# A change to a kernel

A Trainium2 kernel in raw Bass. Each change is traced through the code before it is run; then its result is given, and at the end why.

## The inputs

From the reference program:

~~~python
kernel_name = 'mk_xattn_ffn_d1_seqx_r8_4f8848'
~~~

The reference program's inputs, by name, type and shape:

~~~text
x: float32 [4, 256, 256]
ctx_1024: float32 [4, 256, 128]
L0_xattn_in_proj_w: float32 [256, 128]
L0_xattn_conv_w: float32 [256, 4]
L0_xattn_conv_b: float32 [256]
L0_xattn_x_proj_w: float32 [40, 256]
L0_xattn_dt_proj_w: float32 [256, 8]
L0_xattn_dt_proj_b: float32 [256]
L0_xattn_A_log: float32 [256, 16]
L0_xattn_D: float32 [256]
L0_ffn_sw1: float32 [2, 256, 176]
L0_ffn_sb1: float32 [2, 176]
L0_ffn_sw2: float32 [2, 176, 256]
L0_ffn_sb2: float32 [2, 256]
L0_ffn_rw1: float32 [32, 256, 176]
L0_ffn_rb1: float32 [32, 176]
L0_ffn_rw2: float32 [32, 176, 256]
L0_ffn_rb2: float32 [32, 256]
L0_ffn_router_w: float32 [256, 32]
L0_ffn_router_b: float32 [32]
~~~

## The kernel

This version passes the check below.

~~~python
from contextlib import ExitStack
import concourse.bass as bass
from concourse import mybir
F32 = mybir.dt.float32
F32R = mybir.dt.float32r
BF16 = mybir.dt.bfloat16
ALU = mybir.AluOpType
ACT = mybir.ActivationFunctionType
AX = mybir.AxisListType
P = 128
B, L, DX = 4, 256, 256
DC_IN = 128
KD = DX // P
NS, DR, KC = 16, 8, 4
NR, NSH, HID, TOPK = 32, 2, 176, 6
NT_S = -(-NSH * HID // P)
NT_R = NR * HID // P
NT = NT_S + NT_R
PAIRS = [[0, 1], [2]] + [[t, t + 1] for t in range(NT_S, NT, 2)]
NP = len(PAIRS)
NPR = NT_R // 2
NC = NS // 2
NBC = 3 * 2 * NS
NXA = NBC + DR
EPS = 1e-5
LOWEST = -3.0e38
HUGE = 3.0e38
WCH = 4
NW = -(-NT // WCH)
PAR = {}
_at = 0
for _name, _n in (("win", DX), ("cw", KD * KC), ("cb", KD), ("xall", KD * NXA), ("dtw", DX), ("dtb", KD),
                  ("alog", KD * NS), ("dd", KD), ("rw", KD * NR), ("rb", NR), ("b1", NT), ("ident", P)):
    PAR[_name] = (_at, _at + _n)
    _at += _n
NPAR = _at
NPAR_EARLY = PAR["cb"][1]
TURN_AT = 1
SKEW = 3
RING = 6
B2_AT = 4
UNITS = []
for _c in range(NC):
    UNITS += [(("B", _c), 2 * _c), (("C", _c), 2 * _c + 1)]
    for _k in range(KD):
        _u = 2 * _c + _k
        UNITS += [(("decay", _c, _k), max(_u - 1, 0)), (("bu", _c, _k), _u), (("scan", _c, _k), _u),
                  (("prod", _c, _k), _u), (("fold", _c, _k), _u)]
ZGATE = [("stats", 2), ("rs1", 3), ("nb1", 4), ("zz", 5), ("ez1", 6), ("ez2", 7), ("ez3", 8), ("zmul", 10)]
BACK = [("yfold", 16), ("x1", 17), ("mean", 18), ("centre", 19), ("var", 20), ("r2", 20), ("norm", 20), ("logits", 21),
        ("xh", 21), ("xl", 21), ("top", 21), ("ex", 22), ("gates", 22)]
THIS = UNITS + ZGATE + BACK
NEXT = [("xin", 14), ("cv0", 15), ("taps", 16), ("econv", 17), ("uclip", 17), ("usig", 18), ("u", 19), ("xall", 20),
        ("dtl", 21), ("split", 21), ("dt", 21), ("sp", 22), ("delta", 23)]
BEHIND = ("mean", "logits", "xall", "dt")
HEAD = [(n, 0) for n in ("xin", "cv0", "taps", "econv", "uclip", "usig", "u", "xall", "dtl", "dt", "split", "sp", "delta")]
for _c in range(NC):
    HEAD += [(("B", _c), 0)]
    HEAD += [(("decay", _c, _k), 0) for _k in range(KD)] + [(("bu", _c, _k), 0) for _k in range(KD)]
    HEAD += [(n, 0) for n in ((), ("stats",), ("rs1", "nb1"), ("zz",), ("ez1",), ("ez2",), ("ez3",), ("zmul",))[_c]]
    HEAD += [(("scan", _c, _k), 0) for _k in range(KD)]
    HEAD += [(("C", _c), 0)] + [(("prod", _c, _k), 0) for _k in range(KD)] + [(("piece", _c), 0)]
    HEAD += [(("sum", _c - 1), 0)] if _c else []
HEAD += [("rest", 0), ("xin", 1), ("cv0", 1), (("sum", NC - 1), 0), ("x1", 0), ("taps", 1), ("mean", 0), ("centre", 0),
         ("econv", 1), ("uclip", 1), ("usig", 1), ("var", 0), ("r2", 0), ("norm", 0), ("u", 1), ("xh", 0), ("logits", 0),
         ("xl", 0), ("top", 0), ("ex", 0), ("gates", 0)]
OPEN = [[("xall", 1), ("dtl", 1), ("split", 1)], [("dt", 1), ("sp", 1), ("delta", 1)],
        [(n, 1) for q in range(SKEW) for n, at in THIS if at == q]]
SPLIT = []
BIG = 2.0 ** 63
def xattn_ffn_kernel(nc: bass.Bass, xT_d, xr_d, ctx_d, par_d, small_d, w1_d, w2_d, selg_d, selbc_d, out_d):
    ctx = ExitStack()
    with ctx:
        def sb(name, shape, dt=F32):
            return ctx.enter_context(nc.sbuf_tensor(name, shape, dt))
        def ps(name, shape, dt=F32):
            return ctx.enter_context(nc.psum_tensor(name, shape, dt))
        def sem(name):
            return ctx.enter_context(nc.semaphore(name))
        xr = sb("xr", [P, B, KD, DX])
        ctxT = sb("ctxT", [P, B, L])
        par = sb("par", [P, NPAR])
        small = sb("small", [NR + NSH, DX])
        w1h = sb("w1h", [P, NT, KD * P], F32R)
        w1l = sb("w1l", [P, NT, KD * P], F32R)
        w2 = sb("w2", [P, RING, 2, DX])
        w2l = sb("w2l", [P, 4, 2, DX], F32R)
        w2h = sb("w2h", [P, 4, 2, DX], F32R)
        selg = sb("selg", [3 * NR, NT_R, P], BF16)
        selbc = sb("selbc", [3 * 2 * NS, 2 * NS], BF16)
        def pv(name):
            return par[:, PAR[name][0]:PAR[name][1]]
        win, cb, dtb, dd, rb, b1, ident = (pv(n) for n in ("win", "cb", "dtb", "dd", "rb", "b1", "ident"))
        xall = pv("xall").rearrange("p (k m) -> p k m", k=KD)
        cw = pv("cw").rearrange("p (k m) -> p k m", k=KD)
        rw = pv("rw").rearrange("p (k m) -> p k m", k=KD)
        dtw = pv("dtw")[NBC:NXA, :]
        b2x = small[:]
        identb = sb("identb", [P, P], BF16)
        meanw = sb("meanw", [P, P])
        aneg = sb("aneg", [P, KD * NS])
        epsc = sb("epsc", [P, 1])
        st6 = sb("st6", [P, KD, 6])
        mv = sb("mv", [P, KD, 2])
        rs1 = sb("rs1", [P, KD])
        nb1 = sb("nb1", [P, KD])
        cv = sb("cv", [P, KD, L])
        e1 = sb("e1", [P, KD, L])
        rec = sb("rec", [P, KD, L])
        u = sb("u", [P, KD, L])
        bcs = sb("bcs", [96, L], BF16)
        delta = sb("delta", [P, KD, L])
        du = sb("du", [P, KD, L])
        sz = sb("sz", [P, KD, L])
        dA = sb("dA", [P, KD, 2 * L])
        bu = sb("bu", [P, KD, 2 * L])
        pr = sb("pr", [P, KD, 2 * L])
        ya = sb("ya", [P, KD, 2 * L])
        x1 = sb("x1", [P, 2, KD, L])
        bcr, bcm, dtl = bu[0:96, 0, 0:L], bu[0:96, 1, 0:L // 2].bitcast(BF16), rec[NBC:NXA, 0, :]
        v, sp, ez = rec, e1, cv
        y = pr[:, :, 0:L]
        xc, xs, sq = ya[:, :, 0:L], ya[:, :, L:2 * L], y
        r2, n1, n2 = pr[:, 0, L:2 * L], pr[:, 1, L:2 * L], pr[:, 0, 0:L]
        xh = sb("xh", [P, 2, KD, L], F32R)
        xl = sb("xl", [P, 2, KD, L], F32R)
        lg = sb("lg", [P, 2, NR + 2])
        m8 = sb("m8", [P, 2, 8])
        nm = sb("nm", [P, 2])
        sink = sb("sink", [P, 1])
        rep = sb("rep", [P, 2, NR + 2])
        ex = sb("ex", [P, 2, NR])
        mask = sb("mask", [P, 2, NR])
        em = sb("em", [P, 2, NR])
        sm = sb("sm", [P, 2])
        rsm = sb("rsm", [P, 2])
        g34 = sb("g34", [P, 2, NR + NSH])
        gr = sb("gr", [P, 2, NR])
        g3 = sb("g3", [P, 2, 3, NR], BF16)
        gst = sb("gst", [3 * NR, L], BF16)
        gT = sb("gT", [NR + NSH, L])
        stage = sb("stage", [P, 2, WCH * KD * P])
        hg = stage[:].rearrange("p h (a b l) -> p (h a) b l", a=2, b=2)
        hh = sb("hh", [P, 4, 2, L], F32R)
        hl = sb("hl", [P, 4, 2, L], F32R)
        z = [ps(f"z{i}", [P, 2, L]) for i in range(2)]
        gb = [ps(f"gb{i}", [P, 2, L]) for i in range(2)]
        acc = ps("acc", [P, KD, L])
        bb = ps("bb", [P, 2, L])
        cc = ps("cc", [P, 2, L])
        misc = ps("misc", [P, 2, L])
        miscb = misc[:].rearrange("p a b -> p (a b)").bitcast(BF16)
        ld_early = sem("ld_early")
        ld_ctx, ld_par, ld_xr, ld_xT, ld_sel, ld_selg = (sem(n) for n in
                                                         ("ld_ctx", "ld_par", "ld_xr", "ld_xT", "ld_sel", "ld_selg"))
        ld_w1 = [sem(f"ld_w1_{i}") for i in range(2)]
        ld_w2 = [sem(f"ld_w2_{i}") for i in range(RING)]
        w1h_done, w1l_done = sem("w1h_done"), sem("w1l_done")
        dve_front_step, dve_z_step, dve_back_step, dve_router_step = (sem(n) for n in ("dve_front_step", "dve_z_step",
                                                                                        "dve_back_step",
                                                                                        "dve_router_step"))
        act_front_step, act_z_step = sem("act_front_step"), sem("act_z_step")
        aexp_done, aneg_done, const_done = sem("aexp_done"), sem("aneg_done"), sem("const_done")
        names = ["xin_done", "conv_done", "econv_done", "u_done", "xall_done", "dtl_done", "bcs_done", "dt_done",
                 "v_done", "sp_done", "delta_done", "zz_done", "ez_done", "zmul_done", "b_ready", "c_ready", "bu_done", "da_ready",
                 "scan_done", "prod_done", "y_folded", "x1_done", "xs_done", "mean_done", "sq_done", "var_done", "r2_done",
                 "xh_done", "xl_done", "logits_done", "nm_done", "ex_done", "g3_done", "turned", "gates_done",
                 "z_ready", "relu_done", "hg_done", "ot_done", "stored", "lnvar_done", "aggr_done", "rs1_done", "nb1_done",
                 "cv0_done", "y_added", "uclip_done", "usig_done", "gb_ready", "hh_done", "hl_done", "w2h_done", "w2l_done",
                 "l2_done"]
        S = {n: sem(n) for n in names}
        block = ctx.enter_context(nc.Block())
        def wait_w2(eng, b, p):
            eng.wait_ge(ld_w2[p % RING], b * (16 * NP // RING) + 16 * (p // RING + 1))
        class Steps:
            def __init__(self, eng, s, per):
                self.eng, self.s, self.n, self.per, self.base = eng, s, per, per, 0
            def start(self, b):
                assert self.n == self.per, self.n
                self.n, self.base = 0, b * self.per
            def did(self, ins):
                ins.then_inc(self.s, 1)
                self.n += 1
            def wait(self):
                self.eng.wait_ge(self.s, self.base + self.n)
            def then(self, ins):
                self.did(ins)
                self.wait()
        def run(eng, pair, step):
            def beside(b, p, this=True, later=True):
                return ([(n, b + 1) for n, at in THIS if this and at == p] +
                        [(n, b + 2) for n, at in NEXT if later and at == p])
            for name, b in HEAD:
                step(name, b)
            for p in range(SKEW):
                pair(0, p, OPEN[p])
            with eng.Fori(0, B - 2) as i:
                for p in range(SKEW, NP):
                    pair(i, p, beside(i, p))
                for p in range(SKEW):
                    pair(i + 1, p, beside(i + 1, p))
            for p in range(SKEW, NP):
                pair(B - 2, p, beside(B - 2, p, later=False))
            for p in range(SKEW):
                pair(B - 1, p, [])
            for p in range(SKEW, NP):
                pair(B - 1, p, [])
        def before(b, p, d):
            return (b, p - d) if p >= d else (b - 1, p - d + NP)
        def exists(b, p, d):
            return not (type(b) is int and b == 0 and p < d)
        def split(b, p):
            return p in SPLIT or (type(b) is int and b == B - 1)
        def nth_split(b, p):
            return b * len(SPLIT) + sum(split(b, q) for q in range(p + 1))
        def first(b):
            return type(b) is int and b == 0
        def products(b, c):
            return (pr, ya)[c % 2] if first(b) else (pr if c else ya)
        @block.sync
        def _(eng):
            eng.dma_start(par[:, 0:NPAR_EARLY], par_d[:, 0:NPAR_EARLY]).then_inc(ld_early, 16)
            eng.dma_start(ctxT[:, 0], ctx_d[:, 0]).then_inc(ld_early, 16)
            eng.dma_start(xr[:, 0], xr_d[:, 0]).then_inc(ld_xr, 16)
            eng.dma_start(par[:, NPAR_EARLY:], par_d[:, NPAR_EARLY:]).then_inc(ld_par, 16)
            eng.dma_start(small[:], small_d).then_inc(ld_par, 16)
            eng.dma_start(selbc[:], selbc_d).then_inc(ld_sel, 16)
            for b in range(2):
                eng.dma_start(x1[:, b], xT_d[:, :, b, :]).then_inc(ld_xT, 16)
            for i in range(NW):
                a, e = i * WCH, min(NT, (i + 1) * WCH)
                if i >= 2:
                    eng.wait_ge(w1l_done, i - 1)
                if i == 4:
                    eng.dma_start(ctxT[:, 1:], ctx_d[:, 1:]).then_inc(ld_ctx, 16)
                eng.dma_start(stage[:, i % 2, 0:(e - a) * KD * P].rearrange("p (t m) -> p t m", m=KD * P),
                              w1_d[:, a:e, :]).then_inc(ld_w1[i % 2], 16)
            eng.dma_start(selg[:], selg_d).then_inc(ld_selg, 16)
            def load_w2(p):
                t, n = PAIRS[p][0], len(PAIRS[p])
                eng.dma_start(w2[:, p % RING, 0:n, :], w2_d[:, t:t + n, :]).then_inc(ld_w2[p % RING], 16)
            for p in range(RING):
                load_w2(p)
            eng.dma_start(xr[:, 1:], xr_d[:, 1:]).then_inc(ld_xr, 16)
            def store(b):
                eng.wait_ge(S["ot_done"], b + 2)
                eng.dma_start(out_d[:, :, b, :], x1[:, b % 2]).then_inc(S["stored"], 16)
            def next_w2(b, p):
                eng.wait_ge(S["l2_done"], b * NP + p + 1)
                load_w2((p + RING) % NP)
            def next_x(b):
                eng.wait_ge(S["stored"], 16 * b + 16)
                eng.dma_start(x1[:, (b + 1) % 2], xT_d[:, :, b + 1, :]).then_inc(ld_xT, 16)
            for p in range(NP):
                next_w2(0, p)
            store(0)
            with eng.Fori(1, B - 1) as i:
                for p in range(NP):
                    if p == 2:
                        next_x(i)
                    next_w2(i, p)
                store(i)
            for p in range(NP - RING):
                next_w2(B - 1, p)
            store(B - 1)
            eng.wait_ge(S["stored"], 16 * (B + 1))
        def xin(b):
            return bb if type(b) is int and b < 2 else misc
        @block.tensor
        def _(pe):
            def sum_states(c):
                for k in range(KD):
                    for j in range(2):
                        if j == 0:
                            pe.wait_ge(S["prod_done"], c * KD + k + 1)
                        mm = pe.matmul(acc[:, k, :], ident, (pr, ya)[c % 2][:, k, j * L:(j + 1) * L],
                                       start=c + k + j == 0, stop=c == NC - 1 and j == 1, skip_group_check=True)
                mm.then_inc(S["y_added"], 1)
            def step(name, b):
                if name[0] == "B":
                    c = name[1]
                    if c:
                        pe.wait_ge(S["bu_done"], (b * NC + c) * KD)
                    else:
                        if first(b):
                            pe.wait_ge(ld_sel, 16)
                        pe.wait_ge(S["bcs_done"], b + 1)
                        pe.wait_ge(S["sp_done"], b + 1)
                    for j in range(2):
                        mm = pe.matmul(bb[:, j, :], selbc[:, 2 * c + j:2 * c + j + 1].broadcast_to([96, P]), bcs[:],
                                       start=True, stop=True)
                    mm.then_inc(S["b_ready"], 1)
                elif name[0] == "C":
                    c = name[1]
                    if c:
                        pe.wait_ge(S["prod_done"], (b * NC + c) * KD)
                    for j in range(2):
                        n = NS + 2 * c + j
                        mm = pe.matmul(cc[:, j, :], selbc[:, n:n + 1].broadcast_to([96, P]), bcs[:],
                                       start=True, stop=True)
                    mm.then_inc(S["c_ready"], 1)
                elif name[0] == "sum":
                    sum_states(name[1])
                elif name == "xin":
                    if first(b):
                        pe.wait_ge(ld_early, 32)
                    else:
                        pe.wait_ge(ld_ctx, 16)
                        pe.wait_ge(S["bu_done"], NC * KD)
                    for k in range(KD):
                        mm = pe.matmul(xin(b)[:, k, :], win[:, k * P:(k + 1) * P], ctxT[:, b, :], start=True, stop=True)
                    mm.then_inc(S["xin_done"], 1)
                elif name == "xall":
                    if first(b):
                        pe.wait_ge(ld_par, 32)
                    pe.wait_ge(S["u_done"], b + 1)
                    for k in range(KD):
                        mm = pe.matmul(cc[0:NXA, 0, :], xall[:, k, :], u[:, k, :], start=k == 0, stop=k == KD - 1)
                    mm.then_inc(S["xall_done"], 1)
                elif name == "dt":
                    pe.wait_ge(S["dtl_done"], b + 1)
                    for k in range(KD):
                        mm = pe.matmul(bb[:, k, :], dtw[:, k * P:(k + 1) * P], dtl, start=True, stop=True)
                    mm.then_inc(S["dt_done"], 1)
                elif name == "mean":
                    if first(b):
                        pe.wait_ge(const_done, 4)
                    pe.wait_ge(S["x1_done"], b + 1)
                    for k in range(KD):
                        mm = pe.matmul(misc[:, 0, :], meanw[:], x1[:, b % 2, k, :], start=k == 0, stop=k == KD - 1)
                    mm.then_inc(S["mean_done"], 1)
                elif name == "var":
                    pe.wait_ge(S["sq_done"], b + 1)
                    for k in range(KD):
                        mm = pe.matmul(misc[:, 0, :], meanw[:], sq[:, k, :], start=k == 0, stop=k == KD - 1)
                    mm.then_inc(S["var_done"], 1)
                elif name == "logits":
                    pe.wait_ge(S["xs_done"], b + 1)
                    for t in range(2):
                        for k in range(KD):
                            mm = pe.matmul(misc[:, t, 0:NR], xs[:, k, t * P:(t + 1) * P], rw[:, k, :],
                                           start=k == 0, stop=k == KD - 1)
                    mm.then_inc(S["logits_done"], 1)
            def turn(b):
                pe.wait_ge(S["g3_done"], b + 1)
                for t in range(2):
                    pe.transpose(miscb[0:3 * NR, t * P:(t + 1) * P], g3[:, t].rearrange("p a b -> p (a b)"), identb[:])
                for t in range(2):
                    mm = pe.transpose(misc[0:NR + NSH, 1, t * P:(t + 1) * P], g34[:, t, :], ident)
                mm.then_inc(S["turned"], 1)
            def second_layer(b, p):
                if split(b, p):
                    pe.wait_ge(S["hl_done"], nth_split(b, p))
                    pe.wait_ge(S["w2l_done"], nth_split(b, p))
                else:
                    pe.wait_ge(S["hg_done"], b * NP + p + 1)
                    wait_w2(pe, b, p)
                if p == 0:
                    pe.wait_ge(S["ot_done"], b + 1)
                for i, t in enumerate(PAIRS[p]):
                    for k in range(KD):
                        one = slice(k * P, (k + 1) * P)
                        parts = [(w2[:, p % RING, i, one], hg[:, p % 4, i, :])]
                        if split(b, p):
                            lo, hi = w2l[:, p % 4, i, one], w2h[:, p % 4, i, one]
                            parts = [(lo, hh[:, p % 4, i, :]), (hi, hl[:, p % 4, i, :]), (hi, hh[:, p % 4, i, :])]
                        for n, (weights, h) in enumerate(parts):
                            last = p == NP - 1 and i + 1 == len(PAIRS[p]) and n + 1 == len(parts)
                            mm = pe.matmul(acc[:, k, :], weights, h, start=t + k + n == 0, stop=last,
                                           skip_group_check=True)
                mm.then_inc(S["l2_done"], 1)
                if p == B2_AT:
                    for k in range(KD):
                        pe.matmul(acc[:, k, :], b2x[:, k * P:(k + 1) * P], gT[:], start=False, stop=False,
                                  skip_group_check=True)
            def pair(b, p, beside):
                if p == 0:
                    pe.wait_ge(S["xl_done"], b + 1)
                if exists(b, p, 2):
                    pe.wait_ge(S["hg_done"], b * NP + p - 1)
                for i, t in enumerate(PAIRS[p]):
                    if t % WCH == 0:
                        pe.wait_ge(w1l_done, t // WCH + 1)
                    for k in range(KD):
                        one = slice(k * P, (k + 1) * P)
                        xh_, xl_ = xh[:, b % 2, k, :], xl[:, b % 2, k, :]
                        pe.matmul(z[p % 2][:, i, :], w1l[:, t, one], xh_, start=k == 0, stop=False)
                        pe.matmul(z[p % 2][:, i, :], w1h[:, t, one], xl_, start=False, stop=False)
                        mm = pe.matmul(z[p % 2][:, i, :], w1h[:, t, one], xh_, start=False, stop=k == KD - 1)
                mm.then_inc(S["z_ready"], 1)
                if PAIRS[p][0] >= NT_S:
                    if PAIRS[p][0] == NT_S:
                        pe.wait_ge(ld_selg, 16)
                        pe.wait_ge(S["gates_done"], b + 1)
                    for i, t in enumerate(PAIRS[p]):
                        mm = pe.matmul(gb[p % 2][:, i, :], selg[:, t - NT_S, :], gst[:], start=True, stop=True)
                    mm.then_inc(S["gb_ready"], 1)
                if p == TURN_AT:
                    turn(b)
                for name, at in beside:
                    if name not in BEHIND:
                        step(name, at)
                if exists(b, p, SKEW):
                    second_layer(*before(b, p, SKEW))
                for name, at in beside:
                    if name in BEHIND:
                        step(name, at)
            run(pe, pair, step)
            for p in range(NP - SKEW, NP):
                second_layer(B - 1, p)
        @block.scalar
        def _(act):
            fr, zs = Steps(act, act_front_step, 3), Steps(act, act_z_step, 3)
            act.preload_act_table_set("natural_log_exp_and_others")
            todo = list(range(NW))
            def split_w1(n):
                for i in todo[:n]:
                    a, e = i * WCH, min(NT, (i + 1) * WCH)
                    act.wait_ge(ld_w1[i % 2], 16 * (i // 2 + 1))
                    act.activation(w1h[:, a:e, :].rearrange("p t m -> p (t m)"), stage[:, i % 2, 0:(e - a) * KD * P],
                                   ACT.Copy).then_inc(w1h_done, 1)
                del todo[:n]
            def step(name, b):
                if name == "cv0":
                    fr.start(b)
                    if first(b):
                        act.wait_ge(ld_early, 32)
                    else:
                        act.wait_ge(S["zmul_done"], b)
                    act.wait_ge(S["xin_done"], b + 1)
                    for k in range(KD):
                        ins = act.activation(cv[:, k, :], xin(b)[:, k, :], ACT.Identity, scale=cw[:, k, KC - 1:KC],
                                             bias=cb[:, k:k + 1])
                    ins.then_inc(S["cv0_done"], 1)
                elif name == "econv":
                    act.wait_ge(S["conv_done"], b + 1)
                    act.activation(e1[:], cv[:], ACT.Exp, scale=-1.0).then_inc(S["econv_done"], 1)
                elif name == "usig":
                    if first(b):
                        act.wait_ge(ld_par, 32)
                        act.activation(aneg[:], pv("alog"), ACT.Exp).then_inc(aexp_done, 1)
                    act.wait_ge(S["uclip_done"], b + 1)
                    fr.then(act.activation(e1[:], e1[:], ACT.Ln))
                    act.activation(e1[:], e1[:], ACT.Exp, scale=-1.0).then_inc(S["usig_done"], 1)
                    if first(b):
                        split_w1(1)
                elif name == "dtl":
                    act.wait_ge(S["xall_done"], b + 1)
                    act.activation(dtl, cc[NBC:NXA, 0, :], ACT.Copy).then_inc(S["dtl_done"], 1)
                    if first(b):
                        split_w1(1)
                elif name == "sp":
                    act.wait_ge(S["dt_done"], b + 1)
                    for k in range(KD):
                        ins = act.activation(sp[:, k, :], bb[:, k, :], ACT.Abs, bias=dtb[:, k:k + 1])
                    fr.then(ins)
                    fr.did(act.activation(sp[:], sp[:], ACT.Exp, scale=-1.0))
                    for k in range(KD):
                        act.activation(v[:, k, :], bb[:, k, :], ACT.Relu, bias=dtb[:, k:k + 1])
                    fr.wait()
                    act.activation(sp[:], sp[:], ACT.Ln, bias=1.0).then_inc(S["sp_done"], 1)
                elif name[0] == "decay":
                    c, k = name[1:]
                    if c:
                        act.wait_ge(S["scan_done"], (b * NC + c - 1) * KD + k + 1)
                    else:
                        act.wait_ge(S["delta_done"], b + 1)
                        if first(b):
                            act.wait_ge(aneg_done, 1)
                    for j in range(2):
                        n = k * NS + 2 * c + j
                        ins = act.activation(dA[:, k, j * L + 1:(j + 1) * L], delta[:, k, 1:L], ACT.Exp,
                                             scale=aneg[:, n:n + 1])
                    ins.then_inc(S["da_ready"], 1)
                elif name[0] == "piece":
                    split_w1(1)
                elif name == "rest":
                    split_w1(len(todo))
                elif name == "rs1":
                    zs.start(b)
                    act.wait_ge(S["aggr_done"], b + 1)
                    zs.then(act.activation(rs1[:], mv[:, :, 1], ACT.Ln, bias=epsc[:]))
                    act.activation(rs1[:], rs1[:], ACT.Exp, scale=-0.5).then_inc(S["rs1_done"], 1)
                elif name == "zz":
                    act.wait_ge(S["nb1_done"], b + 1)
                    for k in range(KD):
                        ins = act.activation(sz[:, k, :], xr[:, b, k, :], ACT.Identity, scale=rs1[:, k:k + 1],
                                             bias=nb1[:, k:k + 1])
                    ins.then_inc(S["zz_done"], 1)
                elif name == "ez1":
                    act.wait_ge(S["zz_done"], b + 1)
                    act.wait_ge(S["u_done"], b + 1)
                    zs.did(act.activation(ez[:], sz[:], ACT.Exp, scale=-1.0))
                elif name == "ez2":
                    zs.wait()
                    zs.did(act.activation(ez[:], ez[:], ACT.Ln, bias=1.0))
                elif name == "ez3":
                    zs.wait()
                    act.activation(ez[:], ez[:], ACT.Exp, scale=-1.0).then_inc(S["ez_done"], 1)
                elif name == "r2":
                    act.wait_ge(S["var_done"], b + 1)
                    act.activation(r2, misc[:, 0, :], ACT.Ln, bias=epsc[:]).then_inc(S["lnvar_done"], 1)
                    act.wait_ge(S["lnvar_done"], b + 1)
                    act.activation(r2, r2, ACT.Exp, scale=-0.5).then_inc(S["r2_done"], 1)
                elif name == "xh":
                    act.wait_ge(S["xs_done"], b + 1)
                    act.activation(xh[:, b % 2], xs, ACT.Copy).then_inc(S["xh_done"], 1)
                elif name == "ex":
                    act.wait_ge(S["nm_done"], b + 1)
                    for t in range(2):
                        ins = act.activation(ex[:, t, :], lg[:, t, 0:NR], ACT.Exp, bias=nm[:, t:t + 1])
                    ins.then_inc(S["ex_done"], 1)
            def pair(b, p, beside):
                if first(b) and p < SKEW:
                    act.wait_ge(w1l_done, NW)
                act.wait_ge(S["z_ready"], b * NP + p + 1)
                for i, t in enumerate(PAIRS[p]):
                    ins = act.activation(hg[:, p % 4, i, :], z[p % 2][:, i, :], ACT.Relu, bias=b1[:, t:t + 1])
                ins.then_inc(S["relu_done"], 1)
                if exists(b, p, 1) and split(*before(b, p, 1)):
                    upper_h(*before(b, p, 1))
                if split(b, p):
                    n = len(PAIRS[p])
                    wait_w2(act, b, p)
                    act.activation(w2h[:, p % 4, 0:n, :], w2[:, p % RING, 0:n, :], ACT.Copy).then_inc(S["w2h_done"], 1)
                if p == TURN_AT:
                    act.wait_ge(S["turned"], b + 1)
                    act.activation(gst[:], miscb[0:3 * NR, 0:L], ACT.Copy)
                    act.activation(gT[:], misc[0:NR + NSH, 1, :], ACT.Copy).then_inc(S["gates_done"], 1)
                for name, at in beside:
                    step(name, at)
            def upper_h(b, p):
                n = len(PAIRS[p])
                act.wait_ge(S["hg_done"], b * NP + p + 1)
                act.activation(hh[:, p % 4, 0:n], hg[:, p % 4, 0:n], ACT.Copy).then_inc(S["hh_done"], 1)
            run(act, pair, step)
            upper_h(B - 1, NP - 1)
        @block.vector
        def _(dve):
            fr, zs = Steps(dve, dve_front_step, 8), Steps(dve, dve_z_step, 2)
            bk, own = Steps(dve, dve_back_step, 8), Steps(dve, dve_router_step, 15)
            dve.memset(epsc[:], EPS).then_inc(const_done, 1)
            dve.memset(meanw[:], 1.0 / DX).then_inc(const_done, 1)
            dve.memset(dA[:].rearrange("p k (j l) -> p (k j) l", j=2)[:, :, 0:1], 0.0).then_inc(const_done, 1)
            dve.memset(lg[:], LOWEST).then_inc(S["ot_done"], 1)
            dve.memset(g34[:], 1.0 / NSH).then_inc(S["stored"], 16)
            def step(name, b):
                if name == "taps":
                    fr.start(b)
                    if first(b):
                        dve.wait_ge(ld_early, 32)
                    dve.wait_ge(S["xin_done"], b + 1)
                    dve.wait_ge(S["cv0_done"], b + 1)
                    for s in range(1, KC):
                        if s > 1:
                            fr.wait()
                        for k in range(KD):
                            ins = dve.scalar_tensor_tensor(cv[:, k, s:], xin(b)[:, k, 0:L - s],
                                                           cw[:, k, KC - 1 - s:KC - s], cv[:, k, s:],
                                                           ALU.mult, ALU.add)
                            if s < KC - 1:
                                fr.did(ins)
                    ins.then_inc(S["conv_done"], 1)
                elif name == "uclip":
                    dve.wait_ge(S["econv_done"], b + 1)
                    dve.tensor_scalar(e1[:], e1[:], BIG, 1.0, ALU.min, ALU.add).then_inc(S["uclip_done"], 1)
                elif name == "u":
                    if first(b):
                        dve.wait_ge(ld_par, 32)
                        dve.tensor_copy(identb[:], ident).then_inc(const_done, 1)
                        dve.wait_ge(aexp_done, 1)
                        dve.tensor_scalar(aneg[:], aneg[:], -1.0, None, ALU.mult).then_inc(aneg_done, 1)
                    dve.wait_ge(S["usig_done"], b + 1)
                    dve.tensor_tensor(u[:], cv[:], e1[:], ALU.mult).then_inc(S["u_done"], 1)
                elif name == "split":
                    dve.wait_ge(S["xall_done"], b + 1)
                    fr.then(dve.tensor_copy(bcs[:], cc[0:96, 0, :]))
                    fr.then(dve.tensor_tensor(bcr, cc[0:96, 0, :], bcs[:], ALU.subtract))
                    fr.then(dve.tensor_copy(bcm, bcr))
                    dve.tensor_copy(bcs[32:64, :], bcm[32:64, :])
                    dve.tensor_tensor(bcs[64:96, :], bcr[64:96, :], bcm[64:96, :],
                                      ALU.subtract).then_inc(S["bcs_done"], 1)
                elif name == "delta":
                    dve.wait_ge(S["sp_done"], b + 1)
                    fr.then(dve.tensor_tensor(delta[:], v[:], sp[:], ALU.add))
                    dve.tensor_tensor(du[:], delta[:], u[:], ALU.mult).then_inc(S["delta_done"], 1)
                elif name[0] == "bu":
                    c, k = name[1:]
                    if c == 0:
                        dve.wait_ge(S["delta_done"], b + 1)
                    else:
                        dve.wait_ge(S["prod_done"], (b * NC + c - 1) * KD + k + 1)
                    dve.wait_ge(S["b_ready"], b * NC + c + 1)
                    dve.tensor_tensor(bu[:, k, :].rearrange("p (j l) -> p j l", j=2), bb[:],
                                      du[:, k:k + 1, :].broadcast_to([P, 2, L]), ALU.mult).then_inc(S["bu_done"], 1)
                elif name[0] == "scan":
                    c, k = name[1:]
                    nth = (b * NC + c) * KD + k + 1
                    dve.wait_ge(S["bu_done"], nth)
                    dve.wait_ge(S["da_ready"], nth)
                    dve.tensor_tensor_scan(bu[:, k, :], dA[:, k, :], bu[:, k, :], 0.0, ALU.mult,
                                           ALU.add).then_inc(S["scan_done"], 1)
                elif name[0] == "prod":
                    c, k = name[1:]
                    dve.wait_ge(S["c_ready"], b * NC + c + 1)
                    if c > 1:
                        if first(b):
                            dve.wait_ge(S["y_added"], c - 1)
                        else:
                            dve.wait_ge(S["y_folded"], ((b - 1) * NC + c - 2) * KD + k + 1)
                    dve.wait_ge(S["scan_done"], (b * NC + c) * KD + k + 1)
                    dve.tensor_tensor(products(b, c)[:, k, :], bu[:, k, :], cc[:].rearrange("p a b -> p (a b)"),
                                      ALU.mult).then_inc(S["prod_done"], 1)
                elif name == "stats":
                    zs.start(b)
                    dve.wait_ge(ld_xr, 16 if first(b) else 32)
                    for k in range(KD):
                        zs.did(dve.bn_stats(st6[:, k, :], xr[:, b, k, :]))
                    zs.wait()
                    dve.memset(sink[:], 0.0)
                    for k in range(KD):
                        ins = dve.bn_aggr(mv[:, k, :], st6[:, k, :])
                    ins.then_inc(S["aggr_done"], 1)
                elif name == "nb1":
                    dve.wait_ge(S["rs1_done"], b + 1)
                    dve.scalar_tensor_tensor(nb1[:], mv[:, :, 0], -1.0, rs1[:], ALU.mult,
                                             ALU.mult).then_inc(S["nb1_done"], 1)
                elif name == "zmul":
                    dve.wait_ge(S["ez_done"], b + 1)
                    dve.tensor_tensor(sz[:], sz[:], ez[:], ALU.mult).then_inc(S["zmul_done"], 1)
                elif name == "x1":
                    bk.start(b)
                    if first(b):
                        dve.wait_ge(S["y_added"], NC)
                    else:
                        dve.wait_ge(S["y_folded"], b * NC * KD)
                    dve.wait_ge(ld_xT, b * 16 + 16)
                    ysum = acc if first(b) else y
                    for k in range(KD):
                        bk.did(dve.scalar_tensor_tensor(y[:, k, :], u[:, k, :], dd[:, k:k + 1], ysum[:, k, :], ALU.mult,
                                                        ALU.add))
                    bk.wait()
                    dve.wait_ge(S["zmul_done"], b + 1)
                    bk.then(dve.tensor_tensor(y, y, sz[:], ALU.mult))
                    dve.tensor_tensor(x1[:, b % 2], y, x1[:, b % 2], ALU.add).then_inc(S["x1_done"], 1)
                elif name == "centre":
                    dve.wait_ge(S["mean_done"], b + 1)
                    bk.then(dve.tensor_tensor(xc, x1[:, b % 2], misc[:, 0:1, :].broadcast_to([P, KD, L]), ALU.subtract))
                    dve.tensor_tensor(sq, xc, xc, ALU.mult).then_inc(S["sq_done"], 1)
                elif name == "norm":
                    dve.wait_ge(S["r2_done"], b + 1)
                    bk.then(dve.scalar_tensor_tensor(n1, misc[:, 0, :], EPS, r2, ALU.add, ALU.mult))
                    bk.then(dve.tensor_tensor(n2, n1, r2, ALU.mult))
                    bk.then(dve.tensor_scalar(n1, n2, -0.5, 1.5, ALU.mult, ALU.add))
                    bk.then(dve.tensor_tensor(n2, n1, r2, ALU.mult))
                    dve.tensor_tensor(xs, xc, n2.rearrange("p (o l) -> p o l", o=1).broadcast_to([P, KD, L]),
                                      ALU.mult).then_inc(S["xs_done"], 1)
                elif name == "xl":
                    dve.wait_ge(S["xh_done"], b + 1)
                    dve.tensor_tensor(xl[:, b % 2], xs, xh[:, b % 2].bitcast(F32), ALU.subtract).then_inc(S["xl_done"], 1)
                elif name == "top":
                    own.start(b)
                    dve.wait_ge(S["logits_done"], b + 1)
                    own.then(dve.tensor_tensor(lg[:, :, 0:NR], misc[:, :, 0:NR],
                                              rb.rearrange("p (o n) -> p o n", o=1).broadcast_to([P, 2, NR]), ALU.add))
                    dve.memset(sink[:], 0.0)
                    for t in range(2):
                        own.did(dve.max(m8[:, t, :], lg[:, t, 0:NR]))
                    own.wait()
                    dve.tensor_scalar(nm[:], m8[:, :, 0], -1.0, None, ALU.mult).then_inc(S["nm_done"], 1)
                elif name == "gates":
                    own.then(dve.memset(m8[:, :, TOPK:8], LOWEST))
                    dve.memset(sink[:], 0.0)
                    for t in range(2):
                        own.did(dve.match_replace(rep[:, t, :], m8[:, t, :], lg[:, t, :], HUGE))
                    own.wait()
                    own.then(dve.tensor_tensor(mask[:], rep[:, :, 0:NR], lg[:, :, 0:NR], ALU.not_equal))
                    dve.wait_ge(S["ex_done"], b + 1)
                    own.then(dve.tensor_tensor(em[:], ex[:], mask[:], ALU.mult))
                    own.then(dve.tensor_reduce(sm[:], em[:], AX.X, ALU.add))
                    own.then(dve.reciprocal(rsm[:], sm[:]))
                    for t in range(2):
                        own.did(dve.tensor_scalar(g34[:, t, 0:NR], em[:, t, :], rsm[:, t:t + 1], None, ALU.mult))
                    own.wait()
                    own.then(dve.tensor_copy(g3[:, :, 0, :], g34[:, :, 0:NR]))
                    own.then(dve.tensor_tensor(gr[:], g34[:, :, 0:NR], g3[:, :, 0, :], ALU.subtract))
                    own.then(dve.tensor_copy(g3[:, :, 1, :], gr[:]))
                    dve.tensor_tensor(g3[:, :, 2, :], gr[:], g3[:, :, 1, :], ALU.subtract).then_inc(S["g3_done"], 1)
            def pair(b, p, beside):
                dve.wait_ge(S["relu_done"], b * NP + p + 1)
                n = len(PAIRS[p])
                if PAIRS[p][0] >= NT_S:
                    dve.wait_ge(S["gb_ready"], b * NPR + p - (NP - NPR) + 1)
                    ins = dve.tensor_tensor(hg[:, p % 4], hg[:, p % 4], gb[p % 2][:], ALU.mult)
                else:
                    ins = dve.tensor_scalar(hg[:, p % 4, 0:n], hg[:, p % 4, 0:n], 1.0 / NSH, None, ALU.mult)
                ins.then_inc(S["hg_done"], 1)
                if exists(b, p, 1) and split(*before(b, p, 1)):
                    lower_h(*before(b, p, 1))
                if p == SKEW - 1 and exists(b, p, SKEW):
                    final(*before(b, p, SKEW)[:1])
                for name, at in beside:
                    step(name, at)
            def lower_h(b, p):
                n = len(PAIRS[p])
                dve.wait_ge(S["hh_done"], nth_split(b, p))
                dve.tensor_tensor(hl[:, p % 4, 0:n], hg[:, p % 4, 0:n], hh[:, p % 4, 0:n].bitcast(F32),
                                  ALU.subtract).then_inc(S["hl_done"], 1)
            def final(b):
                dve.wait_ge(S["l2_done"], b * NP + NP)
                dve.tensor_tensor(x1[:, b % 2], acc[:], x1[:, b % 2], ALU.add).then_inc(S["ot_done"], 1)
            run(dve, pair, step)
            lower_h(B - 1, NP - 1)
            final(B - 1)
        @block.gpsimd
        def _(pool):
            todo = list(range(NW))
            def split_w1(n):
                for i in todo[:n]:
                    a, e = i * WCH, min(NT, (i + 1) * WCH)
                    pool.wait_ge(w1h_done, i + 1)
                    pool.tensor_tensor(w1l[:, a:e, :].rearrange("p t m -> p (t m)"),
                                       stage[:, i % 2, 0:(e - a) * KD * P],
                                       w1h[:, a:e, :].rearrange("p t m -> p (t m)").bitcast(F32),
                                       ALU.subtract).then_inc(w1l_done, 1)
                del todo[:n]
            def step(name, b):
                if name[0] == "piece":
                    pool.wait_ge(S["scan_done"], (name[1] + 1) * KD)
                    split_w1(1)
                elif name[0] == "fold":
                    c, k = name[1:]
                    if c:
                        pool.wait_ge(S["prod_done"], (b * NC + c) * KD + k + 1)
                        if c > 1:
                            pool.wait_ge(S["y_folded"], ((b - 1) * NC + c - 2) * KD + k + 1)
                        pool.tensor_tensor(ya[:, k, :], ya[:, k, :], pr[:, k, :], ALU.add).then_inc(S["y_folded"], 1)
                elif name == "yfold":
                    for k in range(KD):
                        pool.wait_ge(S["y_folded"], ((b - 1) * NC + NC - 2) * KD + k + 1)
                        pool.tensor_tensor(y[:, k, :], ya[:, k, 0:L], ya[:, k, L:2 * L],
                                           ALU.add).then_inc(S["y_folded"], 1)
                elif first(b) and name in ("usig", "dtl"):
                    split_w1(1)
                elif name == "rest":
                    split_w1(len(todo))
            def pair(b, p, beside):
                for name, at in beside:
                    step(name, at)
                if split(b, p):
                    n = len(PAIRS[p])
                    pool.wait_ge(S["w2h_done"], nth_split(b, p))
                    pool.tensor_tensor(w2l[:, p % 4, 0:n, :], w2[:, p % RING, 0:n, :],
                                       w2h[:, p % 4, 0:n, :].bitcast(F32), ALU.subtract).then_inc(S["w2l_done"], 1)
            run(pool, pair, step)
def kernel(**inputs):
    import ml_dtypes
    import numpy as np
    import concourse.bacc as bacc
    from concourse.bass_utils import run_bass_kernel_spmd
    def get(n):
        return np.asarray(inputs[n])
    def halves(a):
        return a.reshape((KD, P) + a.shape[1:]).swapaxes(0, 1)
    x = get("x")
    xa = {k: get("L0_xattn_" + k) for k in ("in_proj_w", "conv_w", "conv_b", "x_proj_w", "dt_proj_w", "dt_proj_b",
                                            "A_log", "D")}
    ff = {k: get("L0_ffn_" + k) for k in ("sw1", "sb1", "sw2", "sb2", "rw1", "rb1", "rw2", "rb2", "router_w",
                                          "router_b")}
    f32 = x.dtype
    ns, off = NSH * HID, NT_S * P
    w1 = np.zeros((DX, NT * P), f32)
    w1[:, :ns] = ff["sw1"].transpose(1, 0, 2).reshape(DX, -1)
    w1[:, off:] = ff["rw1"].transpose(1, 0, 2).reshape(DX, -1)
    w2 = np.zeros((NT * P, DX), f32)
    w2[:ns] = ff["sw2"].reshape(-1, DX)
    w2[off:] = ff["rw2"].reshape(-1, DX)
    b1 = np.zeros((NT * P,), f32)
    b1[:ns] = ff["sb1"].reshape(-1)
    b1[off:] = ff["rb1"].reshape(-1)
    w1 = w1.reshape(KD, P, NT, P).transpose(1, 2, 0, 3).reshape(P, NT, KD * P)
    w2 = w2.reshape(NT, P, DX).transpose(1, 0, 2)
    xp = halves(xa["x_proj_w"].T)
    par = np.zeros((P, NPAR), f32)
    def put(name, a):
        par[:, PAR[name][0]:PAR[name][1]] = a.reshape(P, -1)
    put("win", xa["in_proj_w"].T)
    put("xall", np.concatenate([xp[:, :, DR:]] * 3 + [xp[:, :, :DR]], axis=2))
    par[NBC:NXA, PAR["dtw"][0]:PAR["dtw"][1]] = xa["dt_proj_w"].T
    put("cw", halves(xa["conv_w"]))
    put("cb", halves(xa["conv_b"]))
    put("dtb", halves(xa["dt_proj_b"]))
    put("alog", halves(xa["A_log"]))
    put("dd", halves(xa["D"]))
    put("rw", halves(ff["router_w"]))
    put("rb", np.broadcast_to(ff["router_b"], (P, NR)))
    put("b1", b1.reshape(NT, P).T)
    put("ident", np.eye(P, dtype=f32))
    small = np.zeros((NR + NSH, DX), f32)
    small[:NR] = ff["rb2"]
    small[NR:] = ff["sb2"]
    expert = np.arange(NR * HID) // HID
    selg = np.tile((expert[None, :] == np.arange(NR)[:, None]), (3, 1)).astype(ml_dtypes.bfloat16)
    selbc = np.tile(np.eye(2 * NS), (3, 1)).astype(ml_dtypes.bfloat16)
    arrays = {
        "in_xT": halves(x.transpose(2, 0, 1)),
        "in_xr": halves(x.transpose(1, 0, 2)).swapaxes(1, 2),
        "in_ctx": get("ctx_1024").transpose(2, 0, 1),
        "in_par": par,
        "in_small": small,
        "in_w1": w1,
        "in_w2": w2,
        "in_selg": selg.reshape(3 * NR, NT_R, P),
        "in_selbc": selbc,
    }
    arrays = {k: np.ascontiguousarray(a) for k, a in arrays.items()}
    nc = bacc.Bacc("TRN2", target_bir_lowering=False, num_devices=1, dynamic_dma_scratch_size=1024)
    args = [nc.dram_tensor(k, a.shape, mybir.dt.from_np(a.dtype), kind="ExternalInput").ap() for k, a in arrays.items()]
    out = nc.dram_tensor("out_0", (P, KD, B, L), F32, kind="ExternalOutput").ap()
    xattn_ffn_kernel(nc, *args, out)
    r = run_bass_kernel_spmd(nc, [arrays], core_ids=[0])
    o = r.results[0]["out_0"]
    return np.ascontiguousarray(o.transpose(2, 3, 1, 0).reshape(B, L, DX))
~~~

## The check

Each version is built for the chip and then run in the instruction-level simulator with its race detector on. The run must end, and the outputs must be finite and agree with the reference within bounds. A version can fail by a data race, a semaphore race, a deadlock, NaN or inf, wrong values, a read of memory that it has not written, or a refusal by the build. The simulator fills memory that was never written with NaN and refuses most reads of bytes that still belong to an earlier tile.

## Change 1, to the kernel above

~~~diff
--- before.py
+++ after.py
@@ -53,19 +53,25 @@
 NEXT = [("xin", 14), ("cv0", 15), ("taps", 16), ("econv", 17), ("uclip", 17), ("usig", 18), ("u", 19), ("xall", 20),
         ("dtl", 21), ("split", 21), ("dt", 21), ("sp", 22), ("delta", 23)]
 BEHIND = ("mean", "logits", "xall", "dt")
-HEAD = [(n, 0) for n in ("xin", "cv0", "taps", "econv", "uclip", "usig", "u", "xall", "dtl", "dt", "split", "sp", "delta")]
+HEAD = [(("warm", None, 11), 0), ("xin", 0), ("cv0", 0), ("taps", 0), (("warm", "conv_done", 6), 0), ("econv", 0), ("uclip", 0),
+        (("warm", "uclip_done", 6), 0), ("usig", 0), (("warm", "usig_done", 4), 0), ("u", 0), ("xall", 0), ("dtl", 0),
+        ("dt", 0), ("split", 0), ("sp", 0), ("delta", 0)]
 for _c in range(NC):
     HEAD += [(("B", _c), 0)]
     HEAD += [(("decay", _c, _k), 0) for _k in range(KD)] + [(("bu", _c, _k), 0) for _k in range(KD)]
-    HEAD += [(n, 0) for n in ((), ("stats",), ("rs1", "nb1"), ("zz",), ("ez1",), ("ez2",), ("ez3",), ("zmul",))[_c]]
+    HEAD += [(n, 0) for n in (("stats",), ("rs1", "nb1"), ("zz",), ("ez1",), ("ez2",), ("ez3",), ("zmul",), ())[_c]]
+    HEAD += [("xin", 1), ("cv0", 1)] if _c == NC - 1 else []
     HEAD += [(("scan", _c, _k), 0) for _k in range(KD)]
     HEAD += [(("C", _c), 0)] + [(("prod", _c, _k), 0) for _k in range(KD)] + [(("piece", _c), 0)]
     HEAD += [(("sum", _c - 1), 0)] if _c else []
-HEAD += [("rest", 0), ("xin", 1), ("cv0", 1), (("sum", NC - 1), 0), ("x1", 0), ("taps", 1), ("mean", 0), ("centre", 0),
-         ("econv", 1), ("uclip", 1), ("usig", 1), ("var", 0), ("r2", 0), ("norm", 0), ("u", 1), ("xh", 0), ("logits", 0),
-         ("xl", 0), ("top", 0), ("ex", 0), ("gates", 0)]
-OPEN = [[("xall", 1), ("dtl", 1), ("split", 1)], [("dt", 1), ("sp", 1), ("delta", 1)],
-        [(n, 1) for q in range(SKEW) for n, at in THIS if at == q]]
+HEAD += [("taps", 1), ("econv", 1), (("sum", NC - 1), 0), (("warm", None, 14), 0), ("x1", 0), (("warm", "conv_done", 14), 1),
+         ("mean", 0), (("warm", None, 8), 0), ("uclip", 1), ("usig", 1), ("rest", 0), ("centre", 0), ("u", 1), ("var", 0),
+         ("r2", 0), ("xall", 1), (("warm", None, 4), 0), ("dtl", 1), ("norm", 0), ("dt", 1), (("warm", None, 6), 0),
+         ("xh", 0), ("logits", 0), ("xl", 0), ("sp", 1), ("split", 1), ("top", 0), ("ex", 0), ("delta", 1)]
+OPEN = [[("gates", 0)],
+        [(n, 1) for n in (("B", 0), ("C", 0), ("decay", 0, 0), ("decay", 0, 1), ("bu", 0, 0), ("scan", 0, 0), ("prod", 0, 0))],
+        [(n, 1) for n in (("decay", 1, 0), ("bu", 0, 1), ("scan", 0, 1), ("prod", 0, 1), ("B", 1), ("bu", 1, 0),
+                          ("scan", 1, 0), ("prod", 1, 0), ("fold", 1, 0), "stats")]]
 SPLIT = []
 BIG = 2.0 ** 63
 def xattn_ffn_kernel(nc: bass.Bass, xT_d, xr_d, ctx_d, par_d, small_d, w1_d, w2_d, selg_d, selbc_d, out_d):
@@ -97,6 +103,7 @@
         dtw = pv("dtw")[NBC:NXA, :]
         b2x = small[:]
         identb = sb("identb", [P, P], BF16)
+        ones = sb("ones", [P, L], BF16)
         meanw = sb("meanw", [P, P])
         aneg = sb("aneg", [P, KD * NS])
         epsc = sb("epsc", [P, 1])
@@ -167,7 +174,7 @@
                  "xh_done", "xl_done", "logits_done", "nm_done", "ex_done", "g3_done", "turned", "gates_done",
                  "z_ready", "relu_done", "hg_done", "ot_done", "stored", "lnvar_done", "aggr_done", "rs1_done", "nb1_done",
                  "cv0_done", "y_added", "uclip_done", "usig_done", "gb_ready", "hh_done", "hl_done", "w2h_done", "w2l_done",
-                 "l2_done"]
+                 "l2_done", "ones_done"]
         S = {n: sem(n) for n in names}
         block = ctx.enter_context(nc.Block())
         def wait_w2(eng, b, p):
@@ -301,6 +308,12 @@
                     mm.then_inc(S["c_ready"], 1)
                 elif name[0] == "sum":
                     sum_states(name[1])
+                elif name[0] == "warm":
+                    pe.wait_ge(S["ones_done"], 1)
+                    if name[1]:
+                        pe.wait_ge(S[name[1]], b + 1)
+                    for _ in range(name[2]):
+                        pe.matmul(z[0][:, 0, :], ones[:, 0:P], ones[:], start=True, stop=True)
                 elif name == "xin":
                     if first(b):
                         pe.wait_ge(ld_early, 32)
@@ -459,6 +472,8 @@
                         act.activation(v[:, k, :], bb[:, k, :], ACT.Relu, bias=dtb[:, k:k + 1])
                     fr.wait()
                     act.activation(sp[:], sp[:], ACT.Ln, bias=1.0).then_inc(S["sp_done"], 1)
+                    if first(b):
+                        split_w1(1)
                 elif name[0] == "decay":
                     c, k = name[1:]
                     if c:
@@ -539,6 +554,7 @@
         def _(dve):
             fr, zs = Steps(dve, dve_front_step, 8), Steps(dve, dve_z_step, 2)
             bk, own = Steps(dve, dve_back_step, 8), Steps(dve, dve_router_step, 15)
+            dve.memset(ones[:], 1.0).then_inc(S["ones_done"], 1)
             dve.memset(epsc[:], EPS).then_inc(const_done, 1)
             dve.memset(meanw[:], 1.0 / DX).then_inc(const_done, 1)
             dve.memset(dA[:].rearrange("p k (j l) -> p (k j) l", j=2)[:, :, 0:1], 0.0).then_inc(const_done, 1)
@@ -740,7 +756,7 @@
                         pool.wait_ge(S["y_folded"], ((b - 1) * NC + NC - 2) * KD + k + 1)
                         pool.tensor_tensor(y[:, k, :], ya[:, k, 0:L], ya[:, k, L:2 * L],
                                            ALU.add).then_inc(S["y_folded"], 1)
-                elif first(b) and name in ("usig", "dtl"):
+                elif first(b) and name in ("usig", "dtl", "sp"):
                     split_w1(1)
                 elif name == "rest":
                     split_w1(len(todo))
~~~

### Trace

1. The diff, hunk by hunk.
 - `HEAD`: adds `warm` entries; moves the z-gate steps one `_c` earlier; moves `xin`/`cv0` of b=1 into `_c == 7`; moves `xall`, `dtl`, `dt`, `split`, `sp`, `delta` of b=1 into `HEAD`; drops `gates` there.
 - `OPEN`: becomes three literal lists. The old third list was computed from `THIS` for slots below `SKEW`.
 - New SBUF tensor `ones` [128, 256] BF16, 512 bytes per partition; new semaphore `ones_done`.
 - PE step `warm`: matmuls of `ones` into `z[0][:, 0, :]`.
 - ACT `sp` and Pool `sp` at b=0: one more `split_w1(1)`.
 - DVE: `dve.memset(ones[:], 1.0)` with `ones_done` +1.

2. Space. NT = 3 + 44 = 47 and NPAR = 1037. The large tensors are w1h+w1l 96256, w2 12288, w2l+w2h 16384, selg 11264, hh+hl 16384, stage 8192, dA/bu/pr/ya 16384, xh+xl 8192, xr 8192, ctxT 4096, x1 4096, par 4148, small 1024, seven L-wide F32 tensors 14336. With bcs, gT, gst, identb, meanw, selbc, aneg and the remaining router and statistics tensors the sum is 226644 bytes, 227156 with `ones`. The Trainium skill (SBUF) gives 224 KiB = 229376 active bytes; less the 1024 of `dynamic_dma_scratch_size` that is 228352. About 1200 bytes remain, and rounding the small tensors up to 32 bytes costs under 300. It fits.

3. `warm` operands. `ones[:, 0:P]` is K=128, M=128 and `ones[:]` has N=256, both BF16, with F32 output of 1 KiB inside bank z[0]. Legal. Are the bytes written first? `pe.wait_ge(S["ones_done"], 1)` follows the memset's own increment. Does anyone else touch z[0] then? The first reader is the relu in `pair(0, 0)`, which waits `z_ready` >= 1, incremented after every `HEAD` warm on the in-order PE. The real group starts with `start=k == 0`. Closed.

4. Can the waits inside `warm` block? The b=0 ones name `conv_done`, `uclip_done` and `usig_done` >= 1, each placed after its producer. The b=1 one needs `conv_done` >= 2: DVE `taps`,1 stands before `x1`,0 and needs only `xin`,1 and `cv0`,1, both earlier on PE and ACT. No cycle.

5. `split_w1` counts. NW = 12. ACT: usig 1, dtl 1, sp 1, eight pieces, rest 1, which gives 12. Pool the same through `name in ("usig", "dtl", "sp")`. Chunk 2 needs `ld_w1[0]` >= 32, whose DMA waits `w1l_done` >= 1, supplied by Pool's `usig` chunk. The load of `ctxT[:, 1:]` at i=4 waits `w1l_done` >= 3, available before `xin`,1. Closed.

6. Early `xin`,1 and `cv0`,1. PE overwrites `bb` after `bu_done` >= 16, so `bu`(7,1) has finished reading. ACT overwrites `cv` (alias `ez`) after `zmul_done` >= 1; DVE `zmul` now sits at `_c` = 6, before `bu`(7,·). Both close.

7. The b=1 front moved into `HEAD`. `xall`,1 writes `cc` after `u_done` >= 2, which DVE issues after every `prod` of b=0 and after `x1`,0 read `u`. `dt`,1 writes `bb` after `dtl_done` >= 2, itself after `taps`,1. `sp`,1 overwrites `e1` after `dt_done` >= 2, later than `u`,1. `split`,1 writes `bcs` and `bu` after `xall_done` >= 2, behind the last `C` matmuls. Step counters: ACT `fr` is 1 + 2 = 3 before `cv0`,1; DVE `fr` is 4 + 3 + 1 = 8 before `taps`,1. No assert fires.

8. `gates`,0 in `OPEN[0]`. `turn(0)` at p=1 waits `g3_done` >= 1, and DVE issues `gates` in pair 0 after its hg work. `prod`(0,0) of b=1 overwrites `xs` in `ya`; `top` waited `logits_done` and `xl` waited `xh_done`, so the readers are done. Closed.

9. Is the new `OPEN` the same set as slots 0..2 of `THIS`? The slots come from `(("decay", _c, _k), max(_u - 1, 0))` with `_u = 2 * _c + _k`.
 - Slot 0: B0, decay(0,0), bu/scan/prod(0,0), decay(0,1).
 - Slot 1: C0, bu/scan/prod(0,1), decay(1,0).
 - Slot 2: B1, bu/scan/prod/fold(1,0), decay(1,1) since _u = 3, and `stats`.
 The fold(0,·) entries do nothing (`if c:`). The new lists hold all the others, but `("decay", 1, 1)` is in none of them. The loop's i=0 trip starts `beside` at p = 3, where `at == p` gives decay(2,0). So decay(1,1) of b=1 is never issued on ACT.

10. Count `da_ready` by hand. b=0 leaves 16. decay(0,0), (0,1), (1,0) of b=1 give 17, 18, 19. At p=3 decay(2,0) waits `scan_done` >= (8+1)*2+1 = 19, met by scan(1,0), and makes 20. DVE scan(1,1) needs nth = (8+1)*2+2 = 20, so it runs on `dA[:, 1]` that still holds the state-pair-0 decay. Those values are wrong but finite, and the accesses stay ordered.

11. Middle trip. scan(2,0) at p=4 needs 21, reached by decay(2,1) at p=4, which waits `scan_done` >= 20. scan(2,1) at p=5 needs 22, reached by decay(3,0) at p=5. Each scan is released by its successor's decay.

12. Last unit. decay(7,1) has _u = 15, slot 14, and brings `da_ready` to 31. At p=15 DVE issues scan(7,1) with nth = (8+7)*2+2 = 32. The next decay is (0,0) of b=2, in slot 0 of the following batch, that is `pair(i + 1, 0, ...)`. Can ACT reach it? DVE is stopped inside pair 15 after its hg work, so `hg_done` = 16. PE pair 17 needs `hg_done` >= 16 and passes; PE pair 18 needs >= 17 and stops. ACT then stops at `z_ready` for pair 18, before pair 23 and the next pair 0. No engine can supply the 32nd increment.

13. Weighing. The certain fault is the dropped decay(1,1) for b=1. It corrupts one scan, but the run then stops for good at scan(7,1) before any output comparison. The warm matmuls, the moved front and the extra weight splits close. The forecast is a hang inside the first loop trip.

Verdict before the run: it deadlocks (chance of passing: 3 in 100).

### Result

The version deadlocked.

~~~text
DeadlockException: Deadlock detected!
simulate(): machine quiescent with 35 timeline(s) still parked — deadlock:
  core 0 I-1062: parked on SemWait { wait: SyncWait { sync_type: semaphore, id: 163, ant_name: Some("hg_done"), wait_mode: sem_ge_reg, wait_value: None, wait_reg: Some("PE_tmp_1059") }, receive_overhead_ns: 29 }
  core 0 I-122: parked on SemWait { wait: SyncWait { sync_type: semaphore, id: 179, ant_name: Some("l2_done"), wait_mode: sem_ge_imm, wait_value: Some(16), wait_reg: None }, receive_overhead_ns: 0 }
  core 0 I-2936: parked on SemWait { wait: SyncWait { sync_type: semaphore, id: 127, ant_name: Some("conv_done"), wait_mode: sem_ge_reg,
~~~

## Trying a fix

Steps 9, 10 and 12 found this: OPEN omits ("decay", 1, 1). The message shows the freeze: hg_done holds the PE, l2_done is wanted at 16 for next_w2(0, 15), and conv_done is likely ACT's econv. The text is cut there.

~~~diff
--- before.py
+++ after.py
@@ -71,5 +71,5 @@
 OPEN = [[("gates", 0)],
         [(n, 1) for n in (("B", 0), ("C", 0), ("decay", 0, 0), ("decay", 0, 1), ("bu", 0, 0), ("scan", 0, 0), ("prod", 0, 0))],
-        [(n, 1) for n in (("decay", 1, 0), ("bu", 0, 1), ("scan", 0, 1), ("prod", 0, 1), ("B", 1), ("bu", 1, 0),
+        [(n, 1) for n in (("decay", 1, 0), ("decay", 1, 1), ("bu", 0, 1), ("scan", 0, 1), ("prod", 0, 1), ("B", 1), ("bu", 1, 0),
                           ("scan", 1, 0), ("prod", 1, 0), ("fold", 1, 0), "stats")]]
 SPLIT = []
~~~

ACT waits for scan_done 18, which scan(0,1) supplies after decay(0,1) has made da_ready 18. The new decay makes da_ready 20, so decay(7,1) reaches 32 and scan(7,1) runs; every scan again reads its own decay. No space or step counter changes. The risk is a fault in the moved front of batch 1 that the deadlock hid; its waits recount cleanly. Chance of passing: 89 in 100.

The patched version passed the check.

The patched version passed, so the run confirms that the restored decay ends the deadlock and that no second fault in the moved front stops the check; it was not run on a chip. The patch cures the fault. It adds no wait beyond the one that each decay carries, and gives up no part of the change. The change's hunks were tested together, so none is proven alone.

## Why change 1 failed

The rule comes from the code: each scan waits for a cumulative `da_ready` count equal to its own number, so a batch must issue exactly NC * KD = 16 decays. Before the change the comprehension over `THIS` took every entry of slots 0 to 2, which kept that count and the write of `dA[:, 1]` together. A chip would hang too, since the wait cannot be met; the Trainium skill on debugging hangs lists unsatisfiable semaphore waits as a cause.

The trace in hindsight. The forecast of a deadlock was right. Step 9 decided it by comparing the `OPEN` lists with the slots of `THIS`; steps 10 to 12 turned the gap into the unmet count of 32.

One detail in step 12 is false: "ACT then stops at `z_ready` for pair 18". ACT stops one pair earlier, at `econv` in pair 17, on `conv_done`, because DVE never reached `taps` of pair 16. The conclusion that no later decay is issued stands.

The patched version keeps the warm matmuls, the moved front and the extra weight splits of steps 2 to 8, so the result settles those doubts together for the simulator. The wrong scan(1,1) values of step 10 come from the same omission; the deadlocked run never reached a comparison of outputs, so no run showed them.

To carry over. When a computed schedule list is replaced by a literal one, compare its entries with the old slots one by one and count the increments of each cumulative semaphore through the last wait, because later increments can hide a missing one for many steps.
